# A change to a kernel

A Trainium2 kernel in raw Bass. Each change is traced through the code before it is run; then its result is given, and at the end why.

## The inputs

The reference program's inputs, by name, type and shape:

~~~text
x: float32 [64, 64, 256]
ctx_1024: float32 [64, 256, 256]
mask_BxS2_bf0: bool [64, 256]
L0_xattn_Wq: float32 [256, 256]
L0_xattn_bq: float32 [256]
L0_xattn_Wk: float32 [256, 256]
L0_xattn_bk: float32 [256]
L0_xattn_Wv: float32 [256, 256]
L0_xattn_bv: float32 [256]
L0_xattn_Wo: float32 [256, 256]
L0_xattn_bo: float32 [256]
L0_attn_Wq: float32 [256, 128]
L0_attn_Wk: float32 [256, 128]
L0_attn_Wg1: float32 [256, 16]
L0_attn_Wg2: float32 [16, 128]
L0_attn_Wv: float32 [256, 256]
L0_attn_Wg: float32 [256, 256]
L0_attn_bg: float32 [256]
L0_attn_Wo: float32 [256, 256]
L0_ffn_shared_gate: float32 [256, 704]
L0_ffn_shared_up: float32 [256, 704]
L0_ffn_shared_down: float32 [704, 256]
L0_ffn_routed_gate: float32 [7, 256, 704]
L0_ffn_routed_up: float32 [7, 256, 704]
L0_ffn_routed_down: float32 [7, 704, 256]
L0_ffn_Wr: float32 [256, 7]
L0_ffn_routing_bias: float32 [7]
~~~

## The kernel

This version passes the check below. Parts that the changes do not touch are left out, as marked.

~~~python
from contextlib import ExitStack
import numpy as np
import concourse.bass as bass
from concourse import mybir
ALU = mybir.AluOpType
ACT = mybir.ActivationFunctionType
AX = mybir.AxisListType
F32 = mybir.dt.float32
BF16 = mybir.dt.bfloat16
F16 = mybir.dt.float16
I32 = mybir.dt.int32
U32 = mybir.dt.uint32
U8 = mybir.dt.uint8
P = 128
D = 256
DK = D // P
NB, SQ, SK = 64, 64, 256
# ... lines 18 to 24 left out
HT = (HID + P - 1) // P
HR = HID - (HT - 1) * P
HH = HID // 2
NE, TOPK = 7, 2
NTILE = NB * SQ // P
R = 2 * P
NSLOT = (NB * SQ * TOPK + NE * (R - 1)) // R
NT = NTILE * P // R + NSLOT
EW_UP, EW_DOWN = DK * 2 * HID, HT * D
EW = EW_UP + EW_DOWN
EARLY = 2
LAST = 6
FIRST = NTILE * P // R - LAST
MID = FIRST + NSLOT
CHUNKS = [(0, 2 * HID), (2 * HID, 4 * HID), (EW_UP, EW_UP + HT * D // 2), (EW_UP + HT * D // 2, EW)]
NCHUNK = len(CHUNKS)
HALF = HT * R // 2
# ... lines 42 to 48 left out
for _name, _n in (("ident", P), ("causal", SK), ("cosk", 32), ("sink", 32), ("cosq", HC), ("sinq", HC),
                  ("par", 2), ("head4", 4), ("gla", NCH * CH), ("upper", P), ("eps", 1), ("lnscale", 1),
                  ("one", 1), ("tile", NSLOT), ("desc", NE), ("iota", P), ("rowid", TOPK), ("spare", 2),
# ... lines 52 to 55 left out
def constants():
# ... lines 57 to 70 left out
    put("ident", np.eye(P))
# ... lines 72 to 83 left out
    put("tile", np.arange(NSLOT)[None, :])
# ... lines 85 to 110 left out
def wait(eng, sem, value):
    if isinstance(value, int) and value <= 0:
        return
    eng.wait_ge(sem, value)
# ... lines 115 to 119 left out
def program(nc, stack, x, ctx_in, pad, xWq, xbq, xWk, xbk, xWv, xbv, xWo, xbo, gWq, gWk, gWg1, gWg2, gWv,
            gWg, gbg, gWo, sgate, sup, sdown, rgate, rup, rdown, Wr, rbias, consts_in, out):
    def sb(name, shape, dt=F32):
        return stack.enter_context(nc.sbuf_tensor(name, shape, dt))
    def sem(name):
        return stack.enter_context(nc.semaphore(name))
    token_in = nc.dram_tensor("token_in", [NTILE * P, D], F32, kind="Internal").ap()
# ... lines 127 to 134 left out
    def place(n, which=None):
# ... lines 136 to 143 left out
    ident = const("ident")
    w_q = place(DK * D).rearrange("p (k n) -> p k n", k=DK)
    w_kv = place(DK * 2 * D).rearrange("p (k n) -> p k n", k=DK)
    w_o = place(2 * D).rearrange("p (a n) -> p a n", a=2)
    w_gqk = place(DK * D).rearrange("p (k n) -> p k n", k=DK)
    w_g1 = place(DK * 16).rearrange("p (k n) -> p k n", k=DK)
    def halves(k, n):
        return [place(k * n // 2).bitcast(F16).rearrange("p (k n) -> p k n", k=k) for _ in range(2)]
    w_gqk_s, w_g1_s, w_gvg_s = halves(DK, D), halves(DK, 16), halves(DK, 2 * D)
    w_g2 = place(P)
    w_gvg = place(DK * 2 * D).rearrange("p (k n) -> p k n", k=DK)
    w_go = place(DK * D).rearrange("p (k n) -> p k n", k=DK)
    w_r = place(DK * NE).rearrange("p (k n) -> p k n", k=DK)
# ... lines 157 to 161 left out
    ident_h1 = place(P // 2).bitcast(F16)
# ... lines 163 to 168 left out
    ctx_t = place(DK * 4 * P).rearrange("p (k n) -> p k n", k=DK)
# ... lines 170 to 172 left out
    k_s = k_swap.rearrange("p t n -> p (t n)").bitcast(F16).rearrange("p (t h s c) -> p t h s c", t=4, h=8, s=2)
    k_t = place(4 * 2 * SK // 2).bitcast(F16).rearrange("p (m b j) -> p m b j", m=4, b=2)
    xn = place(D)
    xn_t = place(DK * P).rearrange("p (k n) -> p k n", k=DK)
# ... lines 177 to 179 left out
    q_s = q_both.bitcast(F16).rearrange("p (s h r c) -> p s h r c", s=2, h=8, r=2)
    q_t = [place(4 * 2 * 2 * SQ // 2).bitcast(F16).rearrange("p (m b a i) -> p m b a i", m=4, b=2, a=2)
# ... lines 182 to 192 left out
    x1n_s = halves(DK, P)
# ... lines 194 to 202 left out
    log_gate = place(P)
    cum = place(2 * SQ).rearrange("p (b i) -> p b i", b=2)
    ref = place(2 * NCH).rearrange("p (b c) -> p b c", b=2)
    q_dec = place(2 * SQ)
    k_dec = place(NCH * 2 * SQ).rearrange("p (c b i) -> p c b i", c=NCH, b=2)
    qs_t = place(2 * SQ)
    q_heads = place(2 * NCH * 4 * CH).rearrange("p (b c h t) -> p b c h t", b=2, c=NCH, h=4)
    k_heads = place(NCH * 2 * SQ).rearrange("p (c b i) -> p c b i", c=NCH, b=2)
    a_t = w_gvg.rearrange("p k n -> p (k n)").rearrange("p (r h c t) -> p r h c t", r=4, h=4, c=NCH)
    a_s = [h.rearrange("p r (h c t) -> p r h c t", h=4, c=NCH) for h in halves(4, 4 * NCH * CH)]
    g_out = place(D)
    g_sq = place(D)
    g_norm = place(D)
    g_norm_t = place(DK * P).rearrange("p (k n) -> p k n", k=DK)
    g_stat = place(4 * H).rearrange("p (k h) -> p k h", k=4)
    x2n = [place(D) for _ in range(2)]
    x2n_s = [w_gqk[:, k, :] for k in range(2)]
    x2n_t = place(DK * P).rearrange("p (k n) -> p k n", k=DK)
    stats = [place(10) for _ in range(3)]
    warena = [0]
    def place2(n):
# ... lines 224 to 230 stand in the diff
    e_hid = place2(HALF)
    e_hid_s = [place2(HT * R // 2).bitcast(F16).rearrange("p (c n) -> p c n", c=HT) for _ in range(2)]
    e_y = place2(2 * D).rearrange("p (a d) -> p a d", a=2)
    w_raw = [place2(2 * HID) for _ in range(2)] + \
        [experts[:, NE - 1, k * 2 * HID:(k + 1) * 2 * HID] for k in range(3)] + \
        [experts[:, NE, k * 2 * HID:(k + 1) * 2 * HID] for k in range(2)]
    w_tok = place2(TOPK * NTILE).rearrange("p (c t) -> p c t", c=TOPK)
    row_out, row_in = (place2(2 * NSLOT) for _ in range(2))
    tile_e = place2(NT).bitcast(I32)
    experts_h = experts[:, :, :].bitcast(F16)
    results = experts[:, 1:, :].rearrange("p e n -> p (e n)")[:, 0:TOPK * NTILE * D]\
        .rearrange("p (c t d) -> p c t d", c=TOPK, t=NTILE)
    spread = experts[:, 3:6, :].rearrange("p e n -> p (e n)")
    n_lane, n_tile = TOPK * NTILE * P // 2, TOPK * NTILE * 2 * NSLOT
    lane_hot = spread[:, 0:n_lane].bitcast(F16).rearrange("p (c t l) -> p c t l", c=TOPK, t=NTILE)
    half_hot = spread[:, n_lane:n_lane + n_tile].bitcast(F16)\
        .rearrange("p (c t v j) -> p c t v j", c=TOPK, t=NTILE, v=2)
    rt = [0]
    def place3(n):
        rt[0] += n
        assert rt[0] <= EW
# ... lines 252 to 263 left out
    r_t = place3(NSLOT * NE).rearrange("p (j e) -> p j e", e=NE)
    r_tf = place3(NSLOT)
# ... lines 266 to 268 left out
    r_slot, r_lane, r_half = (ct(place3(TOPK * NTILE)) for _ in range(3))
    r_lane_i, r_half_i = (ct(place3(TOPK * NTILE).bitcast(I32)) for _ in range(2))
    r_found = place3(2 * 2 * NSLOT).rearrange("p (v j) -> p v j", v=2)
    r_none, r_row = (place3(2 * NSLOT) for _ in range(2))
    ps = stack.enter_context(nc.psum_tensor("ps", [P, 8, 512], F32))
    ps_flat = ps[:, :, :].rearrange("p b n -> p (b n)")
    bank_ta, bank_tb, bank_ma, bank_mb = (ps[:, k, :] for k in range(4, 8))
    def probs_bank(b, r):
        return (bank_ma, bank_mb)[r % 2] if b == 0 else ps[:, r, :]
    S = {}
    for name in """
        cleared mask_step
        consts_loaded kv_loaded q_loaded weights_loaded waits_met fill_ready ctx_loaded ctx_turned
        ctx_t_ready kv_done kv_ready k_prod_ready k_swap_ready k_rot_ready k_turned k_t_ready x_stat_ready
        norm_log x_rstd_ready xn_ready xn_turned xn_t_ready q_done q_nat_ready q_prod_ready q_swap_ready
        q_rot_ready q_turned q_t_ready masks_ready x_res_ready norm_sums scores_done max_ready
        exp_done probs_turned probs_hi_ready probs_lo_ready v_split v_hi_ready a_hi_ready k_hi_ready k_split q_hi_ready q_split q_lo_t_ready g_v_hi_ready av_done inv_ready av_ready
        heads_turned heads_t_ready proj_done x1_ready  x1_stat_ready  x1_rstd_ready x1n_ready
        x1n_turned x1n_hi_ready x1n_lo_ready vg_done g_v_ready gate_ready qkl_done low_t_ready kg_done
        kg_abs_ready kg_min_ready gate_inv gate_silu kg_step  dec_ready dec_k_step
         dec_exp_q dec_exp_k qs_ready q_heads_ready k_heads_ready a_done a_ready go_done go_ready gs_var
# ... lines 290 to 298 stand in the diff
    x_loaded = [sem(f"x_loaded{k}") for k in range(2)]
    pad_loaded = [sem(f"pad_loaded{k}") for k in range(2)]
    x2n_stored = [sem(f"x2n_stored{k}") for k in range(2)]
    chunk_loaded = [sem(f"chunk_loaded{k}") for k in range(5)]
    group_loaded = [sem(f"group_loaded{k}") for k in range(NTILE // GROUP)]
    pairs = x.rearrange("(q b) s d -> q (b s) d", b=2)
    ctx_pairs = ctx_in.rearrange("(q b) (t p) d -> q p (b t) d", b=2, p=P)
# ... lines 306 to 312 stand in the diff
        body(Step(0, 1))
        (third or body)(Step(0, 2))
        for k in range(3, NPAIR - 1):
            body(Step(0, k))
        last(Step(0, NPAIR - 1))
    block = stack.enter_context(nc.Block())
    def apart(eng):
        eng.sem_inc(S["waits_met"], 1)
    @block.sync
    def _(sp):
        sp.dma_start(cst[:, :], consts_in).then_inc(S["consts_loaded"], 16)
        def load_x(j):
            wait(sp, S["x_res_ready"], j.n(1, -1))
            wait(sp, S["xn_ready"], j.n(1, -1))
            apart(sp)
            sp.dma_start(x_in[j.par], pairs[j.n(1)]).then_inc(x_loaded[j.par], 16)
            wait(sp, S["mask_step"], j.n(2, -3))
            apart(sp)
            sp.dma_start(pad_in[j.par].rearrange("p b j -> p (b j)"),
                         pad_pairs[j.n(1)].partition_broadcast(P)).then_inc(pad_loaded[j.par], 16)
        def load_ctx(j):
            wait(sp, S["ctx_turned"], j.n(2))
            apart(sp)
            sp.dma_start(ctx_rows, ctx_pairs[j.n(1)]).then_inc(S["ctx_loaded"], 16)
        def store_x2n(g):
            wait(sp, S["x2n_split"], g.n(2, 2))
            apart(sp)
            sp.dma_start(token_in_t[g.n(1)], x2n_s[g.par]).then_inc(x2n_stored[g.par], 16)
# ... lines 341 to 344 left out
        for dst, src in ((w_kv[:, :, 0:D], kmaj(xWk)), (w_kv[:, :, D:2 * D], kmaj(xWv)),
                         (b_kv[:, 0:D], xbk.partition_broadcast(P)), (b_kv[:, D:2 * D], xbv.partition_broadcast(P))):
            sp.dma_start(dst, src).then_inc(S["kv_loaded"], 16)
        for dst, src in ((w_q, kmaj(xWq)), (b_q, xbq.partition_broadcast(P))):
            sp.dma_start(dst, src).then_inc(S["q_loaded"], 16)
# ... lines 350 to 352 left out
        def wload(dst, src):
            sp.dma_start(dst, src).then_inc(wl, 16)
# ... lines 355 to 367 left out
        wload(w_r, kmaj(Wr))
        wload(b_g, gbg.partition_broadcast(P))
        assert count[0] == WEIGHT_DMAS
        load_ctx(Step(0, 1))
        def step(p, nxt2=True):
            if nxt2:
                load_x(p.next(2))
                load_ctx(p.next(2))
            store_x2n(p.next(-1))
        def first(p):
            load_x(p.next(2))
            load_ctx(p.next(2))
        first(Step(0, 0))
        step(Step(0, 1))
        step(Step(0, 2))
        for k in range(3, NPAIR - 3):
            step(Step(0, k))
        step(Step(0, NPAIR - 3))
        step(Step(0, NPAIR - 2), False)
        step(Step(0, NPAIR - 1), False)
        store_x2n(Step(0, NPAIR - 1))
# ... lines 389 to 404 stand in the diff
            sp.wait_ge(S["sum_step"], TOPK * (2 * pair // GROUP + 1))
            sp.wait_ge(S["y_ready"], t + 1)
            sp.dma_start(out_tiles[tiles].rearrange("t p d -> p t d"), x2_all[:, tiles, :])\
                .then_inc(S["last_store"], 16)
        sp.wait_ge(S["last_store"], 16 * LAST)
        sp.wait_ge(S["first_stored"], 16 * (2 * FIRST // GROUP))
    @block.gpsimd
    def _(pool):
        pool.wait_ge(S["consts_loaded"], 16)
        for k in range(2):
            ins = nc.gpsimd.tensor_tensor(ident_2[:, k * SQ:(k + 1) * SQ], ident[:, 0:SQ], ident[:, SQ:P], ALU.add)
        ins.then_inc(S["fill_ready"], 1)
        nc.gpsimd.tensor_copy(ident_h1, ident).then_inc(S["fill_ready"], 1)
        pool.wait_ge(S["fill_ready"], 2)
        def load_shared():
            w, s = experts[:, 1, :], S["shared_loaded"]
            up = w[:, 0:EW_UP].rearrange("p (k c n) -> p k c n", k=DK, c=2)
            down = w[:, EW_UP:].rearrange("p (c n) -> p c n", c=HT)
            main = (HT - 1) * P
            pool.dma_start(up[:, :, 0, :], sgate.rearrange("(k p) n -> p k n", p=P)).then_inc(s, 16)
            pool.dma_start(up[:, :, 1, 0:HR], sup.rearrange("(k p) n -> p k n", p=P)[:, :, main:]).then_inc(s, 16)
            pool.dma_start(up[:, :, 1, HR:], sup.rearrange("(k p) n -> p k n", p=P)[:, :, 0:main]).then_inc(s, 16)
            pool.dma_start(down[:, 0:HT - 1, :], sdown[0:main, :].rearrange("(c p) n -> p c n", p=P)).then_inc(s, 16)
            for at in (0, HR):
                pool.dma_start(down[at:at + HR, HT - 1, :], sdown[main:, :]).then_inc(s, 16)
        def split_x2(g):
# ... lines 431 to 433 left out
            both = x2n_s[g.par].bitcast(F16)
# ... lines 435 to 493 left out
            if nxt:
                split_k(p.next())
                rope_q(p.next())
                split_v(p.next())
            if gla:
                split_x2(p.next(-1))
        masks_of(Step(0, 0))
        rope_k(Step(0, 0))
        rope_q(Step(0, 0))
        split_k(Step(0, 0))
        split_v(Step(0, 0))
        pool.wait_ge(S["weights_loaded"], 16 * WEIGHT_DMAS)
        def first(p):
            step(p, gla=False)
            load_shared()
        over_pairs(pool, first, step, lambda p: step(p, False))
        split_a(Step(0, NPAIR - 1))
        split_x2(Step(0, NPAIR - 1))
        pool.wait_ge(S["route_step"], ROUTE_PARTS)
        for c in range(TOPK):
            for t in range(NTILE):
                ins = nc.gpsimd.tensor_scalar(lane_hot[:, c, t, :], const("iota"), r_lane[:, c, t:t + 1], None,
# ... lines 516 to 522 stand in the diff
                    out=e_rows[:, a, :], out_offset=None, in_=token_in,
                    in_offset=bass.IndirectOffsetOnAxis(ap=row_in.bitcast(U32)[:, at:at + 1], axis=0))\
                    .then_inc(S["slots_loaded"], 16)
        def scatter(t):
            pool.wait_ge(S["y_ready"], t + 1)
            for a in range(2):
                at = 2 * (t - FIRST) + a
                pool.indirect_dma_start(
                    out=choice_out,
                    out_offset=bass.IndirectOffsetOnAxis(ap=row_out.bitcast(U32)[:, at:at + 1], axis=0),
                    in_=e_y[:, a, :], in_offset=None).then_inc(S["y_stored"], 16)
        pool.wait_ge(S["table_ready"], 1)
        for t in range(FIRST, MID):
            gather(t)
            if t >= FIRST + 3:
                scatter(t - 3)
        for t in range(MID - 3, MID):
            scatter(t)
        pool.wait_ge(S["y_stored"], 32 * NSLOT)
        pool.wait_ge(S["down_done"], MID)
        for m in range(NTILE // GROUP):
            tiles = slice(m * GROUP, (m + 1) * GROUP)
            pool.dma_start(results[:, :, tiles, :], choices[:, :, tiles, :]).then_inc(group_loaded[m], 16)
        for m in range(2 * FIRST // GROUP):
            tiles = slice(m * GROUP, (m + 1) * GROUP)
            pool.wait_ge(S["sum_step"], TOPK * (m + 1))
            pool.dma_start(out_tiles[tiles].rearrange("t p d -> p t d"), x2_all[:, tiles, :])\
                .then_inc(S["first_stored"], 16)
    @block.tensor
    def _(pe):
        def turn(bank, src, done):
            n = len(src)
            for k, a in enumerate(src):
                ins = pe.transpose(bank[:, k * P:(k + 1) * P], a, ident)
# ... lines 557 to 575 left out
        def project_kv(j, t):
# ... lines 577 to 580 left out
            product(bank, [ctx_t[:, k, t * P:(t + 1) * P] for k in range(DK)],
                    [w_kv[:, k, :] for k in range(DK)], S["kv_done"])
        def turn_k(j):
            wait(pe, S["k_split"], j.n(1, 1))
            for g, bank in enumerate((bank_tb, bank_mb)):
                out = bank.bitcast(F16)
# ... lines 587 to 592 left out
        def turn_xn(j):
            wait(pe, S["xn_ready"], j.n(1, 1))
            turn(bank_ta, [xn[:, k * P:(k + 1) * P] for k in range(DK)], S["xn_turned"])
        def project_q(j):
            wait(pe, S["xn_t_ready"], j.n(1, 1))
            product(bank_ta[:, 0:D], [xn_t[:, k, :] for k in range(DK)], [w_q[:, k, :] for k in range(DK)],
                    S["q_done"])
        def turn_q(j):
            wait(pe, S["q_split"], j.n(1, 1))
            out = bank_ta.bitcast(F16)
# ... lines 603 to 608 left out
        def scores(p, b):
# ... lines 610 to 612 left out
            for r in range(4):
                half = slice(SQ * (r % 2), SQ * (r % 2) + SQ)
                pe.matmul(ps[:, r, :].rearrange("p (g j) -> p g j", g=2), ident_2[half, :],
                          bc(masks[p.par][half, b, :], 1, 2), start=True, stop=False)
            for g in range(2):
                for part in range(2):
                    for r in range(4):
                        m = (4 * g + r) // 2
                        half = slice(64 * (r % 2), 64 * (r % 2) + 64)
                        ins = pe.matmul(ps[:, r, g * SK:(g + 1) * SK],
# ... lines 623 to 651 left out
        def g_turn_x(g):
            wait(pe, S["x1n_ready"], g.n(1, 1))
            turn(bank_ta, [x1n[:, k * P:(k + 1) * P] for k in range(DK)], S["x1n_turned"])
# ... lines 655 to 665 left out
        def g_scores(g):
            wait(pe, S["k_heads_ready"], g.n(1, 1))
            wait(pe, S["q_heads_ready"], g.n(1, 1))
            for c in range(NCH):
                for b in range(2):
                    for r in range(4):
                        q = slice(32 * r, 32 * r + 32)
                        ins = pe.matmul(ps[SQ * b:SQ * b + SQ, r, c * 64:(c + 1) * 64], k_heads[q, c, b, :],
                                        q_heads[q, b, c, :, :].rearrange("p h t -> p (h t)"), start=True, stop=True)
            ins.then_inc(S["a_done"], 1)
        def g_values(g):
# ... lines 677 to 679 left out
            for h in range(H):
                for k, m in ((0, 0), (0, 1), (1, 0)):
                    for b in range(2):
                        rows = slice(SQ * b, SQ * b + SQ)
                        ins = pe.matmul(bank_ma[rows, h * GV:(h + 1) * GV],
                                        a_s[k][rows, h // 4, h % 4, :, :].rearrange("p c t -> p (c t)"),
                                        g_v_s[m][rows, 0, h * GV:(h + 1) * GV], start=(k + m == 0), stop=(k == 1))
            ins.then_inc(S["go_done"], 1)
        def g_turn_out(g):
            wait(pe, S["gn_step"], g.n(2, 2))
            turn(bank_ta, [g_norm[:, k * P:(k + 1) * P] for k in range(DK)], S["gn_turned"])
        def g_project_out(g):
            wait(pe, S["gn_t_ready"], g.n(1, 1))
            product(bank_mb[:, 0:D], [g_norm_t[:, k, :] for k in range(DK)], [w_go[:, k, :] for k in range(DK)],
                    S["gproj_done"])
        def g_turn_x2(g):
            wait(pe, S["x2n_ready"], g.n(1, 1))
            turn(bank_mb, [x2n[g.par][:, k * P:(k + 1) * P] for k in range(DK)], S["x2n_turned"])
        def g_logits(g):
            wait(pe, S["x2n_t_ready"], g.n(1, 1))
            product(bank_mb[:, 0:NE], [x2n_t[:, k, :] for k in range(DK)], [w_r[:, k, :] for k in range(DK)],
# ... lines 701 to 787 left out
                turn_heads(p, 1, bank_tb)
                wait(pe, S["av_ready"], p.n(2, 2))
                project_out(p)
            if gla:
                wait(pe, S["x2_ready"], g.n(1, 1))
                g_turn_x2(g)
                g_logits(g)
        pe.wait_ge(S["consts_loaded"], 16)
        pe.wait_ge(S["fill_ready"], 2)
        zero = Step(0, 0)
        turn_ctx(zero)
        turn_xn(zero)
        pe.wait_ge(S["kv_loaded"], 64)
        for t in range(4):
            project_kv(zero, t)
        pe.wait_ge(S["q_loaded"], 32)
        project_q(zero)
        pe.wait_ge(S["q_nat_ready"], 1)
        turn_q(zero)
        pe.wait_ge(S["kv_ready"], 4)
        turn_k(zero)
# ... lines 809 to 829 stand in the diff
                    lo = a * EW + 2 * kk * HID + at
                    ins = pe.matmul(out, experts_h[:, e, lo:lo + P], e_rows_t[k][:, b * DK + kk, :],
# ... lines 832 to 838 stand in the diff
                ins = columns(ps[:, 1 + c // 2, (c % 2) * R:(c % 2 + 1) * R], t, k, e, c * P)
            ins.then_inc(S["gate_done"], 1)
            wait(pe, S["hid_ready"], t * 2 + half)
            for c in blocks_of:
                if c < HT - 1:
                    ins = columns(ps[:, 4 + c // 2, (c % 2) * R:(c % 2 + 1) * R], t, k, e, HID + HR + c * P)
            ins.then_inc(S["up_done"], 1)
        def down(t, e):
            wait(pe, S["hid_lo_ready"], t * 2 + 2)
            wait(pe, S["y_ready"], t)
            for r in range(2):
                out, rows = ps[:, 7, r * D:(r + 1) * D], slice(r * P, (r + 1) * P)
                for c in range(HT - 1):
                    for a, b in ((0, 0), (0, 1), (1, 0)):
                        at = b * EW + EW_UP + c * D
                        pe.matmul(out, e_hid_s[a][:, c, rows], experts_h[:, e, at:at + D],
                                  start=(c == 0 and a + b == 0), stop=False)
                at = EW_UP + (HT - 1) * D
                pe.matmul(out, e_hid_s[0][:, HT - 1, rows], experts_h[:, e, at:at + D], start=False, stop=False)
                ins = pe.matmul(out, e_hid_s[0][0:HR, HT - 1, rows], experts_h[0:HR, e, EW + at:EW + at + D],
# ... lines 859 to 890 stand in the diff
        pe.wait_ge(S["route_step"], ROUTE_HOT)
        pe.wait_ge(S["y_ready"], TABLE - 1)
        for c in range(TOPK):
            for t in range(NTILE):
                ins = pe.matmul(ps[:, 7, 0:4 * NSLOT], lane_hot[:, c, t, :],
                                half_hot[:, c, t, :, :].rearrange("p v j -> p (v j)"),
# ... lines 897 to 919 stand in the diff
        def copy(dst, src, done):
            nc.scalar.activation(dst, src, ACT.Copy).then_inc(done, 1)
        def rstd(k, which, n, m):
            wait(act, S[which + "_stat_ready"], n)
            nc.scalar.activation(stats[k][:, 8:9], stats[k][:, 7:8], ACT.Ln, bias=const("eps"))\
                .then_inc(S["norm_log"], 1)
            wait(act, S["norm_log"], m)
            nc.scalar.activation(stats[k][:, 9:10], stats[k][:, 8:9], ACT.Exp, scale=-0.5)\
                .then_inc(S[which + "_rstd_ready"], 1)
        def ctx_copies(j):
            for k, bank in enumerate((bank_ma, bank_mb)):
                wait(act, S["ctx_turned"], j.n(2, k + 1))
                copy(ctx_t[:, k, :], bank, S["ctx_t_ready"])
        def k_high(j):
            wait(act, S["k_rot_ready"], j.n(1, 1))
            nc.scalar.activation(k_s[:, :, :, 0, :], k_rot.rearrange("p t (h c) -> p t h c", h=8), ACT.Copy)\
                .then_inc(S["k_hi_ready"], 1)
        def v_high(j):
            wait(act, S["kv_ready"], j.n(4, 4))
            wait(act, S["av_done"], j.n(2, -2))
            copy(v_s[j.par][0], kv[:, :, D:2 * D], S["v_hi_ready"])
# ... lines 941 to 944 left out
        def q_low_turned(j):
            wait(act, S["q_t_ready"], j.n(1, 1))
            wait(act, S["scores_done"], j.n(2))
            src = bank_ta.bitcast(F16)[:, 4 * P:8 * P].rearrange("p (m b i) -> p m b i", m=4, b=2)
# ... lines 949 to 951 left out
        def k_copies(j):
            wait(act, S["scores_done"], j.n(2))
            for g, bank in enumerate((bank_tb, bank_mb)):
                wait(act, S["k_turned"], j.n(2, g + 1))
                copy(k_t[:, 2 * g:2 * g + 2, :, :].rearrange("p m b j -> p (m b j)"), bank.bitcast(F16),
                     S["k_t_ready"])
        def exps(p, b, r):
# ... lines 959 to 961 left out
            for g in range(2):
                hp = 4 * g + r
                nc.scalar.activation(probs[b][:, 2 * r + g, :], ps[:, r, g * SK:(g + 1) * SK], ACT.Exp,
                                     bias=neg_max[b][:, hp:hp + 1], accum_out=row_sum[b][:, hp:hp + 1])\
                    .then_inc(S["exp_done"], 1)
        def probs_high(p, b, lo=0, hi=4):
            wait(act, S["av_done"], p.n(2, b))
            for r in range(lo, hi):
                wait(act, S["probs_turned"], p.n(8, 4 * b + r + 1))
                copy(probs_s[0][:, r, :], probs_bank(b, r), S["probs_hi_ready"])
        def heads_copy(p, b, bank):
            wait(act, S["heads_turned"], p.n(2, b + 1))
            wait(act, S["proj_done"], p.n(1))
            copy(heads_t[:, :, b, :], bank[:, 0:P].rearrange("p (a i) -> p a i", a=2), S["heads_t_ready"])
        def two_blocks(dst, bank, turned, n, done):
            wait(act, S[turned], n)
            copy(dst, bank[:, 0:D].rearrange("p (k n) -> p k n", k=DK), S[done])
        def step(p, nxt=True, gla=True, att=True):
# ... lines 980 to 1008 left out
            if gla:
                wait(act, S["gate_ready"], p.n(1))
                nc.scalar.activation(gate_e, gate, ACT.Exp, scale=-1.0).then_inc(S["gate_step"], 1)
                wait(act, S["gate_step"], g.n(2, 1))
                nc.scalar.activation(gate_e, gate_e, ACT.Ln, bias=const("one")).then_inc(S["gate_step"], 1)
                wait(act, S["gate_step"], g.n(2, 2))
# ... lines 1015 to 1057 left out
            if gla:
                wait(act, S["logits_done"], p.n(1))
                copy(logits[:, g.n(1), :] if isinstance(g.n(1), int) else
                     logits[:, bass.ds(g.n(1), 1), :].rearrange("p a e -> p (a e)"), bank_mb[:, 0:NE],
                     S["logits_ready"])
            if att:
                rstd(1, "x1", p.n(1, 1), norm_count(p, 2))
        act.preload_act_table_set("natural_log_exp_and_others")
        act.wait_ge(S["consts_loaded"], 16)
        zero = Step(0, 0)
        rstd(0, "x", 1, 1)
        ctx_copies(zero)
        two_blocks(xn_t, bank_ta, "xn_turned", 1, "xn_t_ready")
        k_high(zero)
        q_high(zero)
        q_low_turned(zero)
        k_copies(zero)
        v_high(zero)
        def third(p):
            step(p)
            act.wait_ge(S["shared_loaded"], 96)
            nc.scalar.activation(experts_h[:, 0, 0:EW], experts[:, 1, :], ACT.Copy, scale=W_SCALE)\
                .then_inc(S["shared_hi"], 1)
        over_pairs(act, lambda p: step(p, gla=False), step, lambda p: step(p, nxt=False), third)
# ... lines 1082 to 1091 stand in the diff
            nc.scalar.activation(e_silu, ps_flat[:, 512 + half * HALF:512 + (half + 1) * HALF], ACT.Silu,
                                 scale=1 / W_SCALE).then_inc(S["silu_ready"], 1)
        def hidden_high(t, half):
            wait(act, S["hid_ready"], t * 2 + half + 1)
            wait(act, S["down_done"], t)
            c = slice(half * HT // 2, (half + 1) * HT // 2)
            copy(e_hid_s[0][:, c, :].rearrange("p c n -> p (c n)"), e_hid, S["hid_hi_ready"])
        def load_chunk(n):
            wait(act, S["chunk_lo_ready"], CHUNK_AFTER[n] + 1)
            if CHUNK_PLACE[n] >= 5:
                act.wait_ge(S["table_ready"], 1)
            e, c = n // NCHUNK, n % NCHUNK
            raw, done = w_raw[CHUNK_PLACE[n]], chunk_loaded[CHUNK_SEM[n]]
            if c < DK:
                act.dma_start(raw[:, 0:HID], rgate[e, c * P:(c + 1) * P, :]).then_inc(done, 16)
                act.dma_start(raw[:, HID:HID + HR], rup[e, c * P:(c + 1) * P, HID - HR:]).then_inc(done, 16)
                act.dma_start(raw[:, HID + HR:2 * HID], rup[e, c * P:(c + 1) * P, 0:HID - HR]).then_inc(done, 16)
            else:
                k = HT // 2
                lo, hi = (c - DK) * k * P, min((c - DK + 1) * k * P, HID)
                full = (hi - lo) // P
                act.dma_start(raw[:, 0:full * D].rearrange("p (c n) -> p c n", n=D),
                              rdown[e, lo:lo + full * P, :].rearrange("(c p) n -> p c n", p=P)).then_inc(done, 16)
                if full < k:
                    for at in (0, HR):
                        act.dma_start(raw[at:at + HR, full * D:k * D], rdown[e, lo + full * P:hi, :])\
                            .then_inc(done, 16)
        def chunk_high(n):
            e, c = n // NCHUNK, n % NCHUNK
            loads = sum(1 if m % NCHUNK == DK else 3 for m in range(n + 1) if CHUNK_SEM[m] == CHUNK_SEM[n])
            act.wait_ge(chunk_loaded[CHUNK_SEM[n]], 16 * loads)
            if n % NCHUNK == 0 and e > 0:
                act.wait_ge(S["chunk_lo_ready"], n)
            if n == 2 * NCHUNK:
                act.wait_ge(S["slot_mm"], 1)
            lo, hi = CHUNKS[c]
            nc.scalar.activation(experts_h[:, 1 + e, lo:hi], w_raw[CHUNK_PLACE[n]][:, 0:hi - lo], ACT.Copy,
                                 scale=W_SCALE).then_inc(S["chunk_hi_ready"], 1)
        def chunks(t, part):
            for n in part_of(chunks_of(t), part):
                for m in range(5, NCHUNK * NE):
                    if max(m - 4, CHUNK_AFTER[m] + 1) == n:
                        load_chunk(m)
                chunk_high(n)
        def tile(t, k, first=False):
            silu(t, 0)
# ... lines 1138 to 1149 stand in the diff
        tile(0, 0, True)
        for t in range(1, FIRST):
            tile(t, t % 2, True)
        for t in range(FIRST, NT - 1):
            tile(t, t % 2)
        for half in range(2):
            silu(NT - 1, half)
            hidden_high(NT - 1, half)
    @block.vector
    def _(dve):
        v = nc.vector
        def copy(dst, src, done):
            v.tensor_copy(dst, src).then_inc(done, 1)
        def norm_stats(k, src, which, n, m):
            v.bn_stats(stats[k][:, 0:6], src).then_inc(S["norm_sums"], 1)
            wait(dve, S["norm_sums"], m)
            apart(dve)
            v.bn_aggr(stats[k][:, 6:8], stats[k][:, 0:6]).then_inc(S[which + "_stat_ready"], 1)
        def norm_apply(k, dst, src, which, done, n):
            wait(dve, S[which + "_rstd_ready"], n)
            v.tensor_scalar(dst, src, stats[k][:, 6:7], stats[k][:, 9:10], ALU.subtract, ALU.mult)\
                .then_inc(S[done], 1)
# ... lines 1172 to 1177 left out
        def max_rows(p, b):
# ... lines 1179 to 1181 left out
            for r in range(4):
                v.tensor_reduce(nm[:, :, r], ps[:, r, :].rearrange("p (g j) -> p g j", g=2), AX.X, ALU.max,
# ... lines 1184 to 1220 left out
        def q_heads_split(j):
            wait(dve, S["q_turned"], j.n(1, 1))
            wait(dve, S["scores_done"], j.n(2))
            src = bank_ta.bitcast(F16)[:, 0:4 * P].rearrange("p (m b i) -> p m b i", m=4, b=2)
# ... lines 1225 to 1232 left out
        def normalise(p, b, bank):
# ... lines 1234 to 1238 left out
            for a in range(2):
                rows = slice(SQ * a, SQ * a + SQ)
                src = bank[rows, 0:D].rearrange("p (h a c) -> p h a c", h=8, a=2)[:, :, a, :]
                ins = v.tensor_tensor(heads_out[b][rows], src, bc(row_inv[rows, :], 2, HC), ALU.mult)
# ... lines 1243 to 1250 left out
        def step(p, nxt=True, gla=True, att=True):
# ... lines 1252 to 1255 left out
            if gla:
                wait(dve, S["x1n_hi_ready"], n)
                v.tensor_tensor(x1n_s[1], bank_ta[:, 0:D].rearrange("p (k n) -> p k n", k=DK), x1n_s[0], ALU.subtract)\
# ... lines 1259 to 1284 left out
            if gla:
# ... lines 1286 to 1296 left out
                copy(ref[:, :, 1:NCH], cum.rearrange("p b (c t) -> p b c t", t=CH)[:, :, 0:NCH - 1, CH - 1],
# ... lines 1298 to 1325 left out
            if gla:
                wait(dve, S["a_done"], n)
                for r in range(4):
                    v.tensor_tensor(a_t[:, r].rearrange("p h c t -> p c h t"), ps[:, r, 0:256].rearrange("p (c h t) -> p c h t", c=NCH, h=4),
# ... lines 1330 to 1387 left out
        v.memset(ref[:, :, 0:1], 0.0).then_inc(S["cleared"], 1)
        dve.wait_ge(S["cleared"], 1)
# ... lines 1390 to 1416 left out
        def hidden(t, half):
            wait(dve, S["up_done"], t * 2 + half + 1)
            wait(dve, S["silu_ready"], t * 2 + half + 1)
            wait(dve, S["hid_lo_ready"], t * 2 + half)
            n = HALF - half * R
            ins = v.scalar_tensor_tensor(out=e_hid[:, 0:n], in0=ps_flat[:, 2048 + half * HALF:2048 + half * HALF + n],
                                         scalar=1 / W_SCALE, in1=e_silu[:, 0:n], op0=ALU.mult, op1=ALU.mult)
            if half:
                ins = v.scalar_tensor_tensor(out=e_hid[0:HR, n:], in0=ps[HR:P, 3, R:2 * R], scalar=1 / W_SCALE,
                                             in1=e_silu[0:HR, n:], op0=ALU.mult, op1=ALU.mult)
            ins.then_inc(S["hid_ready"], 1)
        def hidden_low(t, half):
            wait(dve, S["hid_hi_ready"], t * 2 + half + 1)
            n = HALF - half * R
            c = slice(half * HT // 2, (half + 1) * HT // 2 - half)
            high, low = (h[:, c, :].rearrange("p c n -> p (c n)") for h in e_hid_s)
            ins = v.tensor_tensor(low, e_hid[:, 0:n], high, ALU.subtract)
            if half:
                tail = e_hid_s[0][:, HT - 1, :]
                ins = v.tensor_tensor(tail[HR:P], e_hid[0:HR, n:], tail[0:HR], ALU.subtract)
            ins.then_inc(S["hid_lo_ready"], 1)
        count = [0]
        def link(ins):
            ins.then_inc(S["route_step"], 1)
            count[0] += 1
            dve.wait_ge(S["route_step"], count[0])
        dve.wait_ge(S["logits_ready"], NPAIR)
# ... lines 1444 to 1450 stand in the diff
        link(v.tensor_scalar(r_c, r_e, 1.0, None, ALU.add))
        link(v.reciprocal(r_p, r_c))
        desc = bc(const("desc"), 1, NTILE)
        for c in range(TOPK):
            link(v.tensor_reduce(r_m[:, c, :], r_p, AX.X, ALU.max))
            link(v.tensor_tensor(r_eq, r_p, bc(r_m[:, c, :], 2, NE), ALU.is_equal))
            link(v.tensor_tensor(r_c, r_eq, desc, ALU.mult))
            link(v.tensor_reduce(r_m[:, 2, :], r_c, AX.X, ALU.max))
            link(v.tensor_tensor(r_oh[c], r_c, bc(r_m[:, 2, :], 2, NE), ALU.is_equal))
            if c == 0:
                link(v.scalar_tensor_tensor(out=r_p, in0=r_oh[0], scalar=-4.0, in1=r_p, op0=ALU.mult, op1=ALU.add))
        link(v.memset(r_ones, 1.0))
        link(v.tensor_tensor(r_sel, r_oh[0], r_oh[1], ALU.add))
        assert count[0] == ROUTE_SELECTED
        hidden(0, 0)
        hidden_low(0, 0)
        link(v.tensor_tensor(r_m[:, 3, :], r_m[:, 0, :], r_m[:, 1, :], ALU.add))
        link(v.reciprocal(r_m[:, 4, :], r_m[:, 3, :]))
        for c in range(TOPK):
            link(v.tensor_tensor(w_tok[:, c, :], r_m[:, c, :], r_m[:, 4, :], ALU.mult))
        dve.wait_ge(S["route_mm"], 2)
# ... lines 1472 to 1477 left out
        link(v.tensor_scalar(r_ni, r_cum[:, NTILE - 1, :], float(R - 1), None, ALU.add))
        link(v.tensor_scalar(r_ni, r_ni, R.bit_length() - 1, None, ALU.arith_shift_right))
# ... lines 1480 to 1482 left out
        link(v.tensor_scalar(r_n[:, 3, :], r_n[:, 2, :], float(R), None, ALU.mult))
# ... lines 1484 to 1495 left out
        link(v.tensor_tensor(r_t, bc(const("tile"), 2, NE), bc(r_n[:, 1, :], 1, NSLOT), ALU.is_ge))
# ... lines 1497 to 1499 left out
        link(v.tensor_copy(tile_e[:, FIRST:MID], r_tf))
        def half_of(c):
            link(v.tensor_tensor(half_hot[:, c, :, 1, :], bc(r_half[:, c, :], 2, 2 * NSLOT),
                                 bc(const("iota")[:, 0:2 * NSLOT], 1, NTILE), ALU.is_equal))
# ... lines 1504 to 1506 left out
        def half_tiles(c):
            link(v.tensor_tensor(half_hot[:, c, :, 1, :], half_hot[:, c, :, 1, :], bc(const("tnum"), 2, 2 * NSLOT),
                                 ALU.mult))
        def read_slots():
            dve.wait_ge(S["slot_mm"], 1)
            v.tensor_copy(r_found.rearrange("p v j -> p (v j)"), ps[:, 7, 0:4 * NSLOT]).then_inc(S["slots_read"], 1)
# ... lines 1513 to 1515 left out
            link(v.tensor_tensor(none, none, bc(const("spare"), 1, NSLOT), ALU.mult))
# ... lines 1517 to 1520 left out
            v.memset(r_ones[:, 0:1], 1.0).then_inc(S["table_ready"], 1)
        def shared_result(t, pair):
            wait(dve, S["down_done"], t + 1)
            x2 = x2_all[:, 2 * pair:2 * pair + 2, :].rearrange("p t d -> p (t d)")
            v.scalar_tensor_tensor(out=x2, in0=ps[:, 7, :], scalar=1 / W_SCALE, in1=x2, op0=ALU.mult, op1=ALU.add)\
                .then_inc(S["y_ready"], 1)
        def result(t):
            wait(dve, S["down_done"], t + 1)
            wait(dve, S["y_stored"], t * 32 - 32 * FIRST)
            v.tensor_scalar(e_y.rearrange("p a d -> p (a d)"), ps[:, 7, :], 1 / W_SCALE, None, ALU.mult)\
# ... lines 1531 to 1556 left out
        for t in range(1, TABLE):
# ... lines 1558 to 1571 left out
        for t in range(TABLE, FIRST):
            shared_tile(t)
        hidden(FIRST, 0)
        shared_result(FIRST - 1, FIRST - 1)
        hidden_low(FIRST, 0)
        hidden(FIRST, 1)
        hidden_low(FIRST, 1)
        for t in range(FIRST + 1, MID):
            slot_tile(t)
        def combine(m):
            dve.wait_ge(group_loaded[m], 16)
            for c in range(TOPK):
                wait(dve, S["sum_step"], TOPK * m + c)
# ... lines 1585 to 1588 left out
                ins.then_inc(S["sum_step"], 1)
        slot_tile(MID)
        done = 0
        for t in range(MID + 1, NT):
            hidden(t, 0)
            wait(dve, S["sum_step"], TOPK * done)
            shared_result(t - 1, t - 1 - NSLOT)
# ... lines 1596 to 1599 left out
            for _ in range(GROUPS_AT[t - MID - 1]):
# ... lines 1601 to 1603 left out
        dve.wait_ge(S["sum_step"], TOPK * done)
        shared_result(NT - 1, NT - 1 - NSLOT)
WEIGHT_DMAS = 6 + 1 + 16 + 3
TABLE = 4
# ... lines 1608 to 1641 left out
~~~

## The check

Each version is built for the chip and then run in the instruction-level simulator with its race detector on. The run must end, and the outputs must be finite and agree with the reference within bounds. A version can fail by a data race, a semaphore race, a deadlock, NaN or inf, wrong values, a read of memory that it has not written, or a refusal by the build. The simulator fills memory that was never written with NaN and refuses most reads of bytes that still belong to an earlier tile.

## Change 1, to the kernel above

~~~diff
--- before.py
+++ after.py
@@ -224,7 +224,6 @@
         warena[0] += n
         assert warena[0] <= 8900
         return work[:, warena[0] - n:warena[0]]
-    ident_h = place2(P // 2).bitcast(F16)
     e_rows = place2(2 * D).rearrange("p (a d) -> p a d", a=2)
     e_rows_t = [place2(2 * DK * R // 2).bitcast(F16).rearrange("p (m n) -> p m n", n=R) for _ in range(2)]
     e_silu = place2(HALF)
@@ -290,9 +289,9 @@
         gs_log gs_rstd gn_step  gn_turned gn_t_ready gproj_done x2_ready  x2_stat_ready
          x2_rstd_ready x2n_ready x2n_turned x2n_t_ready logits_done logits_ready x2n_split
         shared_loaded shared_hi shared_lo chunk_hi_ready chunk_lo_ready gate_done hid_hi_ready
-        hid_lo_ready route_step route_exp route_mm table_ready rows_turned rows_t_ready up_done
+        hid_lo_ready route_step route_exp route_mm table_ready rows_turned up_done
         silu_ready hid_ready down_done y_ready a_split gla_hi_ready gla_lo_ready gs_step decay_step
-        gate_step sum_step last_store rows_loaded slots_loaded y_stored first_stored
+        gate_step sum_step last_store slots_loaded y_stored first_stored
         lane_hot_ready slot_mm slots_read
     """.split():
         S[name] = sem(name)
@@ -306,7 +305,7 @@
     pad_pairs = pad.rearrange("(q b) j -> q (b j)", b=2)
     out_tiles = out.rearrange("(q b) s d -> q (b s) d", b=2)
     token_in_t = token_in.rearrange("(p t) d -> t p d", p=P)
-    tokens = token_in.rearrange("(p t a) d -> t a p d", a=2, p=P)
+    tokens = token_in.bitcast(F16).rearrange("(p t a) d -> t a p d", a=2, p=P)
     choices = choice_out[0:TOPK * NTILE * P, :].rearrange("(c p t) d -> p c t d", c=TOPK, p=P)
     def over_pairs(eng, first, body, last, third=None):
         first(Step(0, 0))
@@ -389,16 +388,23 @@
         sp.wait_ge(x2n_stored[0], 16 * NPAIR // 2)
         sp.wait_ge(x2n_stored[1], 16 * NPAIR // 2)
         sp.wait_ge(S["logits_ready"], NPAIR)
-        def load_rows(t, pair):
-            wait(sp, S["rows_turned"], t)
+        def turn_rows(t, rows):
+            wait(sp, S["up_done"], t * 2 - 2)
             apart(sp)
             for a in range(2):
-                sp.dma_start(e_rows[:, a, :], tokens[pair, a]).then_inc(S["rows_loaded"], 16)
+                sp.dma_start_transpose(e_rows_t[t % 2][:, :, a * P:(a + 1) * P], rows[a]).then_inc(S["rows_turned"], 16)
+        def turn_tokens(t, pair):
+            turn_rows(t, [tokens[pair, a] for a in range(2)])
+        def turn_gathered(t):
+            sp.wait_ge(S["slots_loaded"], (t - FIRST + 1) * 32)
+            turn_rows(t, [e_rows[:, a, :].bitcast(F16) for a in range(2)])
         sp.dma_start(r_bias, rbias.partition_broadcast(P)).then_inc(S["consts_loaded"], 16)
         for t in range(FIRST):
-            load_rows(t, t)
+            turn_tokens(t, t)
+        for t in range(FIRST, MID):
+            turn_gathered(t)
         for t in range(MID, NT):
-            load_rows(t, t - NSLOT)
+            turn_tokens(t, t - NSLOT)
         for t in range(MID, NT):
             pair = t - NSLOT
             tiles = slice(2 * pair, 2 * pair + 2)
@@ -516,7 +522,8 @@
                                               ALU.is_equal)
             ins.then_inc(S["lane_hot_ready"], 1)
         def gather(t):
-            pool.wait_ge(S["rows_turned"], t)
+            if t > FIRST:
+                pool.wait_ge(S["rows_turned"], t * 32)
             for a in range(2):
                 at = 2 * (t - FIRST) + a
                 pool.indirect_dma_start(
@@ -809,21 +816,6 @@
         pe.wait_ge(S["weights_loaded"], 16 * WEIGHT_DMAS)
         over_pairs(pe, lambda p: step(p, gla=False), step, lambda p: step(p, nxt=False))
         step(Step(0, NPAIR), nxt=False, att=False)
-        turned = ps[:, 0, :].bitcast(F16)
-        def turn_rows(t, slot=False):
-            if slot:
-                wait(pe, S["slots_loaded"], t * 32 - 32 * (FIRST - 1))
-            else:
-                wait(pe, S["rows_loaded"], t * 32 + 32)
-            turn_loaded(t)
-        def turn_loaded(t):
-            wait(pe, S["rows_t_ready"], t)
-            rows = e_rows.rearrange("p a d -> p (a d)").bitcast(F16)
-            for m in range(2 * DK):
-                for a in range(2):
-                    ins = pe.transpose(turned[:, m * R + a * P:m * R + (a + 1) * P],
-                                       rows[:, (a * 2 * DK + m) * P:(a * 2 * DK + m + 1) * P], ident_h)
-            ins.then_inc(S["rows_turned"], 1)
         def columns(out, t, k, e, at):
             for kk in range(DK):
                 for a, b in ((0, 0), (0, 1), (1, 0)):
@@ -832,7 +824,7 @@
                                     start=(kk == 0 and a + b == 0), stop=(kk == DK - 1 and a == 1))
             return ins
         def up(t, k, e, half):
-            wait(pe, S["rows_t_ready"], t + 1)
+            wait(pe, S["rows_turned"], t * 32 + 32)
             blocks_of = range(half * HT // 2, (half + 1) * HT // 2)
             wait(pe, S["silu_ready"], t * 2 + half)
             for c in blocks_of:
@@ -859,32 +851,22 @@
                                 start=False, stop=True)
             ins.then_inc(S["down_done"], 1)
         pe.wait_ge(S["shared_lo"], 1)
-        pe.wait_ge(S["cleared"], 3)
+        pe.wait_ge(S["cleared"], 2)
         pe.wait_ge(S["a_ready"], 4 * NPAIR)
         pe.wait_ge(S["x2n_t_ready"], NPAIR)
         pe.wait_ge(S["gn_t_ready"], NPAIR)
         pe.wait_ge(S["logits_ready"], NPAIR)
-        turn_rows(0)
         up(0, 0, 0, 0)
         pe.wait_ge(S["route_step"], ROUTE_SELECTED)
         sel = r_sel.rearrange("p t e -> p (t e)")
         pe.matmul(bank_mb[:, L:2 * L], const("upper"), sel, start=True, stop=True).then_inc(S["route_mm"], 1)
         pe.matmul(bank_mb[:, 0:L], r_ones, sel, start=True, stop=True).then_inc(S["route_mm"], 1)
-        turn_rows(1)
         up(0, 0, 0, 1)
         pe.wait_ge(S["route_step"], ROUTE_SELECTED + 6)
-        def tile(t, k, e, e_before, slot=False):
+        def tile(t, k, e, e_before):
             up(t, k, e, 0)
             down(t - 1, e_before)
-            turn_rows(t + 1, slot)
             up(t, k, e, 1)
-        def last_tile(t, e, e_before):
-            up(t, t % 2, e, 0)
-            down(t - 1, e_before)
-            if t + 1 < NT:
-                wait(pe, S["rows_loaded"], (t + 1 - NSLOT) * 32 + 32)
-                turn_loaded(t + 1)
-            up(t, t % 2, e, 1)
         for t in range(1, TABLE):
             tile(t, t % 2, 0, 0)
         pe.wait_ge(S["lane_hot_ready"], TOPK)
@@ -897,23 +879,19 @@
                                 start=(c == 0 and t == 0), stop=(c == TOPK - 1 and t == NTILE - 1))
         ins.then_inc(S["slot_mm"], 1)
         pe.wait_ge(S["slots_read"], 1)
-        for t in range(TABLE, FIRST - 1):
+        for t in range(TABLE, FIRST):
             tile(t, t % 2, 0, 0)
-        tile(FIRST - 1, 1, 0, 0, True)
         pe.wait_ge(S["chunk_lo_ready"], NCHUNK * NE)
         def expert_of(t):
             return pe.value_load(tile_e[0:1, t:t + 1], min_val=0, max_val=NE)
         e_before = 0
         for t in range(FIRST, MID):
             e = expert_of(t)
-            if t + 1 < MID:
-                tile(t, t % 2, e, e_before, True)
-            else:
-                last_tile(t, e, e_before)
+            tile(t, t % 2, e, e_before)
             e_before = e
-        last_tile(MID, 0, e_before)
+        tile(MID, MID % 2, 0, e_before)
         for t in range(MID + 1, NT):
-            last_tile(t, 0, 0)
+            tile(t, t % 2, 0, 0)
         down(NT - 1, 0)
     @block.scalar
     def _(act):
@@ -1082,10 +1060,6 @@
         step(Step(0, NPAIR), nxt=False, att=False)
         act.wait_ge(S["route_step"], 1)
         nc.scalar.activation(r_e, r_z, ACT.Exp, scale=-1.0).then_inc(S["route_exp"], 1)
-        def rows_copy(t, k):
-            wait(act, S["up_done"], t * 2 - 2)
-            wait(act, S["rows_turned"], t + 1)
-            copy(e_rows_t[k].rearrange("p m n -> p (m n)"), ps[:, 0, :].bitcast(F16), S["rows_t_ready"])
         def silu(t, half):
             wait(act, S["gate_done"], t * 2 + half + 1)
             wait(act, S["hid_ready"], t * 2 + half)
@@ -1138,12 +1112,10 @@
             if first:
                 chunks(t, 0)
             hidden_high(t, 0)
-            rows_copy(t + 1, 1 - k)
             if first:
                 chunks(t, 1)
             silu(t, 1)
             hidden_high(t, 1)
-        rows_copy(0, 0)
         act.wait_ge(S["cleared"], 2)
         for n in range(5):
             load_chunk(n)
@@ -1444,7 +1416,6 @@
         dve.wait_ge(x2n_stored[0], 16 * NPAIR // 2)
         dve.wait_ge(x2n_stored[1], 16 * NPAIR // 2)
         v.memset(e_hid, 0.0).then_inc(S["cleared"], 1)
-        v.tensor_copy(ident_h, ident).then_inc(S["cleared"], 1)
         dve.wait_ge(S["consts_loaded"], 32)
         link(v.tensor_tensor(r_z, logits[:, :, :], bc(r_bias, 1, NTILE), ALU.mult))
         dve.wait_ge(S["route_exp"], 1)
~~~

### Trace

1. The diff in order.
- `ident_h` leaves the `work` arena. `e_rows` and everything placed after it move down 64 words.
- Semaphores `rows_t_ready` and `rows_loaded` go. `rows_turned` stays, and DMAs now increment it.
- `tokens` becomes an F16 view of `token_in`: 512 halves per row instead of 256 words.
- SP: `load_rows` becomes `turn_rows`, two transposing DMAs per tile into `e_rows_t[t % 2]`, each with +16 on `rows_turned`. `turn_gathered` is added for tiles FIRST..MID-1, reading `e_rows`.
- Pool: `gather(t)` waits for `rows_turned` at `t * 32`, and not at all for `t == FIRST`.
- PE: the transposes into bank 0 go, `up` waits for `rows_turned >= t * 32 + 32`, `cleared` is awaited at 2, and `last_tile` merges into `tile`.
- ACT: `rows_copy` goes. DVE: the `ident_h` copy goes.

2. `ident_h` and `cleared`. Does anything still read `ident_h`, or wait for a third `cleared`? The only printed reader was the removed `pe.transpose`. The remaining increments are the `ref` memset and the `e_hid` memset, which make 2. PE and ACT both wait for 2, so this closes. The arena shrinks by 256 bytes, a multiple of 32, so the shift alone breaks no 32-byte alignment.

3. Shapes of the transpose. The source `tokens[pair, a]` is [128, 512] in F16: 256 high halves, then 256 low halves. The destination `e_rows_t[t % 2][:, :, a * P:(a + 1) * P]` is [128, 4, 128]. Block m of 128 columns must land in `[:, m, a*P:...]`, as the removed code did with `rows[:, (a * 2 * DK + m) * P ...]`. `columns` reads `e_rows_t[k][:, b * DK + kk, :]`, which is the same numbering.
The Trainium skill's DMA page asks for an SP or ACT issuer, a 2-byte dtype, an SBUF destination and a partition count that is a multiple of 16; all four hold. That page also warns of two transposing streams in flight. Only SP transposes here, and the Pool gathers are plain. How the builder folds 512 columns into four blocks is not printed.

4. First writes to `e_rows_t`. Could an earlier tenant of `work` still be read? SP passes `x2n_stored[0]`, `x2n_stored[1]` and `logits_ready >= NPAIR` before the first transpose. The old `e_rows` load in the same arena stood behind the same three waits. The last logits come after the last pair's projections on PE, and the stores come after Pool's `split_x2`. Those waits also order the `token_in` writes before the reads. No fault shows in the printed lines.

5. Reuse of `e_rows_t[t % 2]`. `wait(sp, S["up_done"], t * 2 - 2)` for t = 2 asks for 2, so both halves of `up(0)` have finished reading buffer 0. For t = 3 it asks for 4, so tile 1 has released buffer 1. The last trip, NT-1, asks for 2·NT-4, so tiles up to NT-3 are done. The write-after-read side closes.

6. The gathered tiles. `gather(FIRST)` has no wait of its own, but `table_ready` precedes it and `e_rows` no longer has an earlier writer. `turn_gathered(FIRST)` waits for `slots_loaded >= 32`. `gather(FIRST + 1)` waits for `rows_turned >= (FIRST + 1) * 32`. At that point SP cannot have issued tile FIRST+1, since it needs `slots_loaded >= 64`. The count can therefore be reached only when every transpose through FIRST has landed, so `e_rows` is safe to overwrite and both counts are exact here.

7. Is there a cycle? `gather(FIRST + 3)` needs tile FIRST+2 turned, which needs `up_done` for tile FIRST. `scatter(FIRST)` needs `down(FIRST)`, issued inside PE's tile FIRST+1, and that tile's rows were gathered two trips earlier. SP's `turn_tokens(MID)` follows `turn_gathered(MID - 1)`, and its wait concerns tile MID-2. No engine waits on something behind itself.

8. `rows_turned` as a count over shared tiles. Can `up(0)` pass `rows_turned >= 32` before tile 0's two transposes have landed? SP trip t = 0 has `up_done` at -2, and `wait` returns for values at or below 0. Trip t = 1 has `up_done` at 0, which is skipped as well. SP therefore issues four transposes with nothing between them but the `apart` increments: two into `e_rows_t[0]` and two into `e_rows_t[1]`. All of them raise the same semaphore, up to 64.

The Trainium skill's DMA page says that a DMA's 16 increments come from engines that finish independently, that completion is not FIFO per issuing engine, and that two DMAs in flight on one semaphore can pass a wait before the earlier one has landed. It asks for one semaphore per in-flight slot. So 32 can be reached by, say, 28 increments from tile 0 and 4 from tile 1. `up(0)` would then read part of `e_rows_t[0]` not yet written.

9. Does a later wait restore exactness? A middle trip: SP at t = 2 waits for `up_done >= 2`, tile 0 only. `up(0)` needed 32. Nothing says that tile 1's transposes have landed, yet tile 2's are issued, and `up(1)` waits for 64 while up to 96 increments are possible. In general `turn_rows(t)` requires tile t-2 consumed, whereas an exact count for `up(t-1)` at `32 * t` requires `rows_turned >= 32 * t` before tile t is issued. No SP line waits on `rows_turned`. The same overlap returns at tiles MID..NT-1.

The removed code had that protection: `wait(sp, S["rows_turned"], t)` held load t until load t-1 had been consumed, so `rows_loaded` was exact. Elsewhere the kernel splits overlapping streams by slot: `x_loaded[j.par]`, `pad_loaded[j.par]`, `x2n_stored[g.par]`, `chunk_loaded[...]`. The suspicion stands.

10. Remaining places. Bank 0 is now idle in the expert phase, so no PSUM conflict arises from it. The merged `tile(MID, MID % 2, 0, e_before)` keeps the order up, down, up, and the parity of `k` matches the `t % 2` of the SP writes. ACT's `silu` still waits for `gate_done`.

11. Weighing. Buffer reuse, the gather handshake and the block numbering close. What remains is the shared `rows_turned` over two tiles in flight, present from the very first pair of tiles and independent of data. The wait at 32 can be met by different increments, a semaphore race. The unordered read of `e_rows_t` by PE is its consequence. The forecast is a report on `rows_turned` at or near `up(0)`. The doubt left is whether the detector treats transposes of one queue as finishing in order.

Verdict before the run: it fails with a semaphore race (chance of passing: 13 in 100).

### Result

The version failed with a semaphore race.

~~~text
SemaphoreRace: PE (I-17195) waits for semaphore $212 rows_turned >= 32, which can be met by SP (I-499) (incremented it to 16), SP (I-500) (incremented it to 32) and also by SP (I-502) (incremented it to 48), SP (I-503) (incremented it to 64): on hardware the wait may pass after either.
~~~

## Trying a fix

Step 8 found it: the message's wait `rows_turned >= 32` is `up(0)`'s; I-499 and I-500 bring tile 0's 32, while I-502 and I-503, which the wait does not count, are tile 1's. Each `e_rows_t` buffer needs its own semaphore, with PE's and Pool's waits recounted.

~~~diff
--- before.py
+++ after.py
@@ -290,5 +290,5 @@
          x2_rstd_ready x2n_ready x2n_turned x2n_t_ready logits_done logits_ready x2n_split
         shared_loaded shared_hi shared_lo chunk_hi_ready chunk_lo_ready gate_done hid_hi_ready
-        hid_lo_ready route_step route_exp route_mm table_ready rows_turned up_done
+        hid_lo_ready route_step route_exp route_mm table_ready up_done
         silu_ready hid_ready down_done y_ready a_split gla_hi_ready gla_lo_ready gs_step decay_step
         gate_step sum_step last_store slots_loaded y_stored first_stored
@@ -299,4 +299,5 @@
     pad_loaded = [sem(f"pad_loaded{k}") for k in range(2)]
     x2n_stored = [sem(f"x2n_stored{k}") for k in range(2)]
+    rows_turned = [sem(f"rows_turned{k}") for k in range(2)]
     chunk_loaded = [sem(f"chunk_loaded{k}") for k in range(5)]
     group_loaded = [sem(f"group_loaded{k}") for k in range(NTILE // GROUP)]
@@ -393,5 +394,6 @@
             apart(sp)
             for a in range(2):
-                sp.dma_start_transpose(e_rows_t[t % 2][:, :, a * P:(a + 1) * P], rows[a]).then_inc(S["rows_turned"], 16)
+                sp.dma_start_transpose(e_rows_t[t % 2][:, :, a * P:(a + 1) * P], rows[a])\
+                    .then_inc(rows_turned[t % 2], 16)
         def turn_tokens(t, pair):
             turn_rows(t, [tokens[pair, a] for a in range(2)])
@@ -524,5 +526,5 @@
         def gather(t):
             if t > FIRST:
-                pool.wait_ge(S["rows_turned"], t * 32)
+                pool.wait_ge(rows_turned[(t - 1) % 2], ((t - 1) // 2 + 1) * 32)
             for a in range(2):
                 at = 2 * (t - FIRST) + a
@@ -825,5 +827,5 @@
             return ins
         def up(t, k, e, half):
-            wait(pe, S["rows_turned"], t * 32 + 32)
+            wait(pe, rows_turned[t % 2], (t // 2 + 1) * 32)
             blocks_of = range(half * HT // 2, (half + 1) * HT // 2)
             wait(pe, S["silu_ready"], t * 2 + half)
~~~

The next increments on a parity come from tile t+2, which SP issues only after `up_done >= 2 * t + 2`, so after both waits of `up(t)`. Pool's wait for tile t-1 precedes `gather(t)`, whose completion SP awaits before tile t+1 or MID. One semaphore is added; no space changes. The remaining risk is a second fault hidden by this one, such as the transposes' block layout or an ordering that `rows_copy` supplied. Chance of passing: 77 in 100.

The patched version passed the check.

The run confirms both parities' counts in the simulator; the patched version was not run on a chip. It also shows no second fault behind the first, the risk named in the forecast. The patch cures the race and gives up no overlap: two tiles' transposes may still be in flight, now on separate semaphores. Separate semaphores are not the only cure, although the try says that each buffer needs its own: a wait of SP for `rows_turned >= 32 * t` before tile t would also make the counts exact, but would keep two tiles' transposes from being in flight together. Pool's wait was exact before and only follows the split. `slots_loaded` needs no such split, since each gather after the first waits for the previous tile's transposes.

## Why change 1 failed

The deciding rule is on the Trainium skill's DMA page: the engines of a DMA finish independently, and the page asks for one semaphore per in-flight slot. Where DMAs raise one semaphore, an uncounted increment is safe only when it is ordered after the wait or after the counted increments; tile 1's are ordered after neither.

On a chip, `up(0)` could read parts of `e_rows_t[0]` that have not landed. The page reports such stale reads on trn2 for another program; this kernel was not run there.

The trace in hindsight. The forecast was right, cause included. Step 8 decided it, and its 28 plus 4 holds when recounted, as do step 5's `2·NT-4` and step 9's 64 against 96. The result settles the doubt of step 11: the detector does not take transposes of one queue as finishing in order. The patched version also settles step 3's open point, the folding of 512 columns into four blocks, for the simulator only. Step 9 is too strict where it says that an exact count requires `rows_turned >= 32 * t` before tile t is issued: increments of tile t that are ordered after both waits of `up(t-1)` would be safe as well. Step 4 rested partly on left-out lines of PE and Pool.

To carry over. When DMAs into several buffers raise one semaphore, check for each wait that every increment it does not count is ordered after that wait or after the increments it counts. A reuse wait two tiles back does not give that order by itself; add the order or give each buffer its own semaphore.
